# A change to a kernel

A Trainium2 kernel in Tile for eight cores. Each change is traced through the code before it is run; then its result is given, and at the end why.

## The inputs

From the reference program:

~~~python
kernel_name = 'mk_cond_resid_d1_seqx_r4_a0b8fd'
_drawn_inputs = setup_float32
def setup_float32(seed: int=0):
    np.random.seed(seed)
    _w = jnp.asarray
    def _rec_inputs():
        import jax
        import jax.numpy as jnp
        _rk = jax.random.key(0)
        x = -0.000125 + 0.9999 * jax.random.normal(jax.random.fold_in(_rk, 1), (32, 256, 256), jnp.float32)
        _lenS = 256 - jax.random.randint(jax.random.fold_in(_rk, 7), (32,), 0, max(1, 256 // 4) + 1, jnp.int32)
        _lenS2 = 256 - jax.random.randint(jax.random.fold_in(_rk, 8), (32,), 0, max(1, 256 // 4) + 1, jnp.int32)
        cond_1024 = -0.00493535 + 1.00056 * jax.random.normal(jax.random.fold_in(_rk, 11), (32, 256), jnp.float32)
        return (x, cond_1024)
    x, cond_1024 = _rec_inputs()
    def _L0_cond_setup():
        import jax, jax.numpy as jnp
        import numpy as np
        import math
        N, T, D, H = (64, 128, 256, 256)
        key = jax.random.key(0)
        k1, k2, k3, k4 = jax.random.split(key, 4)
        x = jax.random.normal(k1, (N, T, D), dtype=jnp.float32)
        h0 = jax.random.normal(k2, (N, H), dtype=jnp.float32)
        Wx = jax.random.normal(k3, (D, 4 * H), dtype=jnp.float32) / math.sqrt(D)
        Wh = jax.random.normal(k4, (H, 4 * H), dtype=jnp.float32) / math.sqrt(H)
        b = jnp.zeros((4 * H,), dtype=jnp.float32)
        return {'x': x, 'h0': h0, 'Wx': Wx, 'Wh': Wh, 'b': b}
    _L0_cond_all = _L0_cond_setup()
    _L0_cond_in = {k: v for k, v in _L0_cond_all.items() if k in ('Wx', 'Wh', 'b')}
    del _L0_cond_all
    return {'x': x, 'cond_1024': cond_1024, 'L0_cond_Wx': _L0_cond_in['Wx'], 'L0_cond_Wh': _L0_cond_in['Wh'], 'L0_cond_b': _L0_cond_in['b']}
def setup_float32(seed=0):
    import zlib
    import numpy as np
    out = dict(_drawn_inputs(seed))
    spreads = {'L0_cond_b': (0.0, 0.1)}
    factors = {'cond_1024': 4.679}
    for name, (base, spread) in spreads.items():
        noise = np.random.default_rng([zlib.crc32(name.encode()), seed]).standard_normal(out[name].shape)
        drawn = base * np.exp(spread * noise) if base else spread * noise
        out[name] = jnp.asarray(drawn.astype(out[name].dtype))
    for name, factor in factors.items():
        out[name] = (out[name] * factor).astype(out[name].dtype)
    return out
def setup_inputs():
    return {k: jnp.asarray(v).astype(jnp.bfloat16) for k, v in setup_float32(0).items()}
~~~

## The kernel

This version passes the check below.

~~~python
from concourse import mybir
import concourse.bass as bass
from concourse.masks import make_identity
BF = mybir.dt.bfloat16
F32 = mybir.dt.float32
ACT = mybir.ActivationFunctionType
ALU = mybir.AluOpType
ENG = mybir.EngineType
S, L, W = 16, 16, 24
K = W + L
R = 4
NP = L // 2
M = 2
KA, KB = W - 1 - M, K - 1 - M
TOLC, TOLH = 2.0 ** -8, 2.0 ** -6
DIRECT = 2
def input_shard_spec():
    return {
        "x": (("core_a", "core_b", "hbm"), None, None),
        "cond_1024": (("core_a", "core_b", "hbm"), None),
    }
def jof(kk):
    return (kk - W) % L
def sof(kk):
    return max(0, -((kk - W) // L))
CH = {"i": 0, "f": 2, "o": 4, "g": 6}
def kernel(tc, ins, outs):
    nc = tc.nc
    x, cond = ins["x"], ins["cond_1024"]
    wx_d, wh_d, b_d = ins["L0_cond_Wx"], ins["L0_cond_Wh"], ins["L0_cond_b"]
    out = outs[0]
    mm = nc.tensor.matmul
    act = nc.scalar.activation
    tt = nc.vector.tensor_tensor
    with (
        tc.sbuf_pool(name="const", bufs=1) as const,
        tc.sbuf_pool(name="work", bufs=2) as work,
        tc.psum_pool(name="psum", bufs=1) as psum,
    ):
        xsb = const.tile([128, 8, 256], BF, name="xsb")
        wx = const.tile([128, 2, 1024], BF, name="wx")
        wh = const.tile([128, 2, 1024], BF, name="wh")
        bia = const.tile([128, 128], BF, name="bia")
        nc.vector.memset(bia[:], 0.0)
        h0 = const.tile([R, 256], BF, name="h0")
        xo = const.tile([128, NP, 256], BF, name="xo")
        xin = x[:, :, :].flatten().rearrange("(p j d) -> p j d", p=128, j=8)
        nc.sync.dma_start(out=xsb[:, 0:3], in_=xin[:, 0:3])
        nc.sync.dma_start(out=bia[0:8], in_=b_d[:].rearrange("(m p) -> m p", p=128))
        nc.sync.dma_start(out=wx[:], in_=wx_d[:, :].rearrange("(k p) g -> p k g", p=128))
        nc.sync.dma_start(out=h0[:], in_=cond[:, :])
        nc.sync.dma_start(out=wh[:], in_=wh_d[:, :].rearrange("(k p) g -> p k g", p=128))
        nc.sync.dma_start(out=xsb[:, 3:8], in_=xin[:, 3:8])
        xv = x[:, :, :].flatten().rearrange("(q n t d) -> t q n d", q=R * S, t=2, d=256)
        for par in range(2):
            nc.sync.dma_start(out=xo[64 * par:64 * par + 64], in_=xv[par])
        zz = const.tile([128, 384], BF, name="zz")
        nc.vector.memset(zz[:], 0.0)
        warm = const.tile([128, 1], F32, name="warm")
        act(warm[:], zz[:, 0:1], ACT.Sigmoid)
        idt = const.tile([128, 128], BF, name="idt")
        make_identity(nc, idt[:])
        sel = const.tile([128, 8, 64], BF, name="sel")
        nc.gpsimd.memset(sel[:], 0.0)
        nc.gpsimd.affine_select(
            out=sel[:], in_=sel[:], compare_op=ALU.not_equal, fill=1.0, base=0,
            pattern=[[-1, 8], [0, 64]], channel_multiplier=1,
        )
        hB = [const.tile([128, 2, 2, 2, S], BF, name=f"h{u}") for u in range(2)]
        cA = const.tile([128, 2, 2, 2, S], F32, name="cA")
        cc = [cA[:, g] for g in range(2)]
        hS = const.tile([128, 2, 2, 2, S], BF, name="hS")
        cS = const.tile([128, 2, 2, 2, S], F32, name="cS")
        h0T = const.tile([128, 2, R], BF, name="h0T")
        one = const.tile([128, 1], BF, name="one")
        good = const.tile([128, 1], BF, name="good")
        goods = const.tile([128, 8, 1], BF, name="goods")
        flag = const.tile([1, 1], mybir.dt.int32, name="flag")
        xT = const.tile([128, 8, 2, 2, R, S], BF, name="xT")
        xw = [const.tile([128, 8, R, S], BF, name=f"xw{j}") for j in range(L)]
        bbc = const.tile([128, 8, R * S], F32, name="bbc")
        osb = [const.tile([128, 256], BF, name=f"osb{p}") for p in range(NP)]
        every = [const.tile([128, 8, 256], BF, name=f"every{p}") for p in range(NP)]
        nc.vector.memset(cA[:], 0.0)
        nc.vector.memset(one[:], 1.0)
        for u in range(2):
            nc.vector.memset(hB[u][:], 0.0)
        bank = {n: psum.tile([128, 512], F32, name=f"b{n}") for n in ("f0", "f1", "i", "g", "o")}
        pb = [psum.tile([128, 512], F32, name=f"bp{b}") for b in range(2)]
        ob = psum.tile([128, 512], F32, name="bout")
        def gv(g, n):
            b, off = (bank[f"f{g}"], 0) if n == "f" else (bank[n], 64 * g)
            return b[:, off:off + 64].rearrange("p (m r s) -> p m r s", m=2, r=2)
        px = [b[:, 0:256].rearrange("p (m q) -> p m q", m=4) for b in pb]
        def prep_mm(kk, b):
            j = jof(kk)
            for m in range(4 * b, 4 * b + 4):
                for k in range(2):
                    mm(px[b][:, m % 4, :], wx[:, k, m * 128:(m + 1) * 128], xT[:, j % 8, k, j // 8].rearrange("p r s -> p (r s)"), start=(k == 0), stop=(k == 1))
        def prep_ev(kk, b):
            dst = xw[jof(kk)][:, 4 * b:4 * b + 4].rearrange("p m r s -> p m (r s)")
            bb = bbc[:, 4 * b:4 * b + 4]
            if b == 0:
                t = work.tile([128, 4, R * S], F32, name="pe0")
                nc.scalar.copy(t[:], px[0])
                nc.gpsimd.tensor_tensor(out=dst, in0=t[:], in1=bb, op=ALU.add)
            else:
                tt(out=dst, in0=px[1], in1=bb, op=ALU.add)
        def transp(jp, pt):
            for k in range(2):
                mm(pt[:, k * 128:(k + 1) * 128], xsb[:, jp, k * 128:(k + 1) * 128], idt[:], start=True, stop=True)
        def transp_ev(jp, pt, eng):
            src = pt.rearrange("p (k q h) -> p k h q", k=2, h=2)
            dst = xT[:, jp].rearrange("p k h r s -> p k h (r s)")
            if eng == "v":
                nc.vector.tensor_copy(dst, src)
            else:
                nc.scalar.copy(dst, src)
        def dummy(n, dst):
            mm(dst[:, 0:n], zz[:, 0:128], zz[:, 0:n], start=True, stop=True)
        def inj(g, kk, names):
            if kk >= K:
                return
            sg = sof(kk)
            j = jof(kk)
            for n in names:
                c = CH[n]
                dst = gv(g, n)[:, :, :, sg:S]
                if kk < DIRECT:
                    mm(dst, bia[:], sel[:, c:c + 2, 0:2 * (S - sg)], start=True, stop=False)
                    for m in range(2):
                        for k in range(2):
                            mm(gv(g, n)[:, m, :, sg:S], wx[:, k, (c + m) * 128:(c + m + 1) * 128], xT[:, j % 8, k, j // 8, 2 * g:2 * g + 2, 0:S - sg], start=False, stop=(kk == 0 and m == 1 and k == 1))
                else:
                    mm(dst, idt[:], xw[j][:, c:c + 2, 2 * g:2 * g + 2, 0:S - sg], start=True, stop=False)
        def hmm(g, kk, n):
            if kk == 0:
                return
            a = slice(sof(kk), S)
            for m in range(2):
                for k in range(2):
                    c0 = (CH[n] + m) * 128
                    mm(gv(g, n)[:, m, :, a], wh[:, k, c0:c0 + 128], hB[(kk - 1) % 2][:, k, g, :, a], start=False, stop=(k == 1 and m == 1))
        tmp = [dict(), dict()]
        def gate(g, kk, n):
            a = slice(sof(kk), S)
            t = tmp[g][n] = work.tile([128, 2, 2, S], BF if n == "o" else F32, name=f"s{n}{g}")
            act(t[:, :, :, a], gv(g, n)[:, :, :, a], ACT.Tanh if n == "g" else ACT.Sigmoid)
        def tanhc(g, kk):
            a = slice(sof(kk), S)
            t = tmp[g]["t"] = work.tile([128, 2, 2, S], BF, name=f"th{g}")
            act(t[:, :, :, a], cc[g][:, :, :, a], ACT.Tanh)
        def fc(g, kk):
            a = slice(sof(kk), S)
            t = tmp[g]["fc"] = work.tile([128, 2, 2, S], F32, name=f"fc{g}")
            tt(out=t[:, :, :, a], in0=tmp[g]["f"][:, :, :, a], in1=cc[g][:, :, :, a], op=ALU.mult)
        def ig(g, kk):
            a = slice(sof(kk), S)
            t = tmp[g]["ig"] = work.tile([128, 2, 2, S], F32, name=f"ig{g}")
            tt(out=t[:, :, :, a], in0=tmp[g]["i"][:, :, :, a], in1=tmp[g]["g"][:, :, :, a], op=ALU.mult)
        def cadd(g, kk):
            a = slice(sof(kk), S)
            tt(out=cc[g][:, :, :, a], in0=tmp[g]["fc"][:, :, :, a], in1=tmp[g]["ig"][:, :, :, a], op=ALU.add)
        def hout(g, kk):
            a = slice(sof(kk), S)
            tt(out=hB[kk % 2][:, :, g, :, a], in0=tmp[g]["o"][:, :, :, a], in1=tmp[g]["t"][:, :, :, a], op=ALU.mult)
        def out_x(kk):
            q = 64 * (jof(kk) % 2)
            mm(ob[q:q + 64, 0:256], idt[:, q:q + 64], xo[:, jof(kk) // 2], start=True, stop=False, tile_position=(0, q))
        def out_mm(kk):
            q = 64 * (jof(kk) % 2)
            for k in range(2):
                mm(ob[q:q + 64, k * 128:(k + 1) * 128], hB[kk % 2][:, k].rearrange("p g r s -> p (g r s)"), idt[:], start=False, stop=(k == 1), tile_position=(0, q))
        def out_ev(kk):
            p = jof(kk) // 2
            nc.scalar.copy(osb[p][:], ob[:, 0:256])
        AX = mybir.AxisListType
        def check():
            oks = []
            for n, a, b, tol in (("c", cA, cS, TOLC), ("h", hB[KB % 2], hS, TOLH)):
                d = work.tile([128, 8, S - 1], F32, name=f"d{n}")
                m = work.tile([128, 2], F32, name=f"m{n}")
                ok = work.tile([128, 1], F32, name=f"ok{n}")
                av, bv = a[:].rearrange("p a b r s -> p (a b r) s"), b[:].rearrange("p a b r s -> p (a b r) s")
                tt(out=d[:], in0=av[:, :, 0:S - 1], in1=bv[:, :, 1:S], op=ALU.subtract)
                nc.vector.tensor_reduce(out=m[:, 0:1], in_=d[:], op=ALU.max, axis=AX.XY, apply_absolute_value=True)
                nc.vector.tensor_reduce(out=m[:, 1:2], in_=av[:, :, 0:S - 1], op=ALU.max, axis=AX.XY, apply_absolute_value=True)
                nc.vector.scalar_tensor_tensor(out=ok[:], in0=m[:, 1:2], scalar=tol, in1=m[:, 0:1], op0=ALU.mult, op1=ALU.is_ge)
                oks.append(ok)
            tt(out=good[:], in0=oks[0][:], in1=oks[1][:], op=ALU.mult)
        with (
            tc.collective(replica_groups=[list(range(8))], shared_outs=[e[:] for e in every] + [goods[:]], sems=NP + 1) as col,
            tc.manual_schedule(engines={ENG.PE, ENG.Activation, ENG.DVE}),
        ):
            ov = out[:, :, :].flatten().rearrange("(R q j d) -> j q R d", R=8, q=R * S, j=L)
            def send(kk, col=col):
                p = jof(kk) // 2
                n = col.remote_dma_broadcast_einops(every[p][:], osb[p][:], remote_sem=col.sems[p], repeat="R p f -> S p R f")
                col.wait_inc(col.sems[p], n, acquire=[every[p][:]])
                for par in range(2):
                    nc.sync.dma_start(out=ov[2 * p + par], in_=every[p][64 * par:64 * par + 64])
            for i in range(20):
                dummy(128, bank["f0"])
            for jp, e in enumerate("vaa"):
                transp(jp, bank["iog"[jp]][:, 0:256])
                transp_ev(jp, bank["iog"[jp]][:, 0:256], e)
            for b in range(2):
                mm(px[b], bia[:], sel[:, 4 * b:4 * b + 4], start=True, stop=True)
            hp = ob[:, 0:2 * R].rearrange("p (k r) -> p k r", k=2)
            for k in range(2):
                mm(hp[:, k], h0[:, k * 128:(k + 1) * 128], idt[:R, :R], start=True, stop=True)
            for b in range(2):
                nc.vector.tensor_copy(bbc[:, 4 * b:4 * b + 4], px[b])
            nc.vector.tensor_copy(h0T[:], hp)
            for s in range((W - 1) // L + 1):
                for u in range(2):
                    nc.gpsimd.tensor_copy(hB[u][:, :, :, :, s], h0T[:].rearrange("p k (g r) -> p k g r", g=2))
            for i in range(4):
                dummy(128, bank["f0"])
            def gates(g, kk):
                for n in "fig":
                    inj(g, kk, n)
                    hmm(g, kk, n)
                    gate(g, kk, n)
                inj(g, kk, "o")
                hmm(g, kk, "o")
            for kk in range(K):
                pk = kk + 2 if DIRECT <= kk + 2 < L + DIRECT else None
                ek = kk + 1 if DIRECT <= kk + 1 < L + DIRECT else None
                ok = kk - 1 if kk - 1 >= W else None
                tj = kk + 3 if kk + 3 < 8 else None
                gates(0, kk)
                if kk > 0:
                    if ek is not None and ek > DIRECT:
                        prep_ev(ek, 1)
                    if kk - 1 != KB:
                        hout(1, kk - 1)
                fc(0, kk)
                ig(0, kk)
                cadd(0, kk)
                gate(0, kk, "o")
                if tj is not None:
                    transp(tj, ob[:, 0:256])
                    transp_ev(tj, ob[:, 0:256], "a")
                gates(1, kk)
                if ok is not None:
                    out_x(ok)
                    out_mm(ok)
                elif pk is None:
                    dummy(384, ob)
                fc(1, kk)
                ig(1, kk)
                tanhc(0, kk)
                hout(0, kk)
                gate(1, kk, "o")
                if pk is not None:
                    prep_mm(pk, 0)
                    prep_ev(pk, 0)
                    prep_mm(pk, 1)
                if pk == DIRECT:
                    prep_ev(pk, 1)
                cadd(1, kk)
                if ok is not None and jof(ok) % 2 == 1:
                    out_ev(ok)
                    send(ok)
                tanhc(1, kk)
                if kk == KA + 1:
                    nc.gpsimd.tensor_copy(hS[:], hB[KA % 2][:])
                if kk == KA:
                    nc.gpsimd.tensor_copy(cS[:], cA[:])
                if kk == KB:
                    hout(1, kk)
                    check()
                    n = col.remote_dma_broadcast_einops(goods[:], good[:], remote_sem=col.sems[NP], repeat="R p f -> S p R f")
                    col.wait_inc(col.sems[NP], n, acquire=[goods[:]])
            hout(1, K - 1)
            out_x(K - 1)
            out_mm(K - 1)
            out_ev(K - 1)
            send(K - 1)
            mm(pb[0][0:1, 0:8], one[:], goods[:].rearrange("p R f -> p (R f)"), start=True, stop=True)
            with nc.allow_low_precision("a count up to 1024"):
                nc.vector.tensor_reduce(out=flag[:], in_=pb[0][0:1, 0:8], op=ALU.add, axis=AX.X)
        ngood = nc.values_load(flag[0:1, 0:1], min_val=0, max_val=1024, skip_runtime_bounds_check_because="sum of 1024 zeros and ones")
        with tc.If(ngood < 1024):
            hE, cE = hB[(K - 1) % 2], cA
            with tc.For_i(0, S):
                hN = work.tile([128, 2, 2, 2, S], BF, name="hN")
                cN = work.tile([128, 2, 2, 2, S], F32, name="cN")
                nc.vector.tensor_copy(hN[:], hE[:])
                nc.vector.tensor_copy(cN[:], cE[:])
                nc.vector.tensor_copy(hE[:, :, :, :, 0], h0T[:].rearrange("p k (g r) -> p k g r", g=2))
                nc.vector.memset(cE[:, :, :, :, 0], 0.0)
                for a in range(2):
                    nc.vector.tensor_copy(hE[:, a, :, :, 1:S], hN[:, a, :, :, 0:S - 1])
                    nc.vector.tensor_copy(cE[:, a, :, :, 1:S], cN[:, a, :, :, 0:S - 1])
                for kk in range(W, K):
                    for g in range(2):
                        for n in "figo":
                            inj(g, kk, n)
                            hmm(g, kk, n)
                            gate(g, kk, n)
                        fc(g, kk)
                        ig(g, kk)
                        cadd(g, kk)
                        tanhc(g, kk)
                        hout(g, kk)
                    out_x(kk)
                    out_mm(kk)
                    if jof(kk) % 2 == 1:
                        out_ev(kk)
            with tc.collective(replica_groups=[list(range(8))], shared_outs=[e[:] for e in every], sems=NP) as col:
                for kk in range(W + 1, K, 2):
                    send(kk, col)
~~~

## The check

Each version is built for the chip and then run in the instruction-level simulator with its race detector on. The run must end, and the outputs must be finite and agree with the reference within bounds. A version can fail by a data race, a semaphore race, a deadlock, NaN or inf, wrong values, a read of memory that it has not written, or a refusal by the build. The simulator fills memory that was never written with NaN and refuses most reads of bytes that still belong to an earlier tile. Tile gives a tile its slot at its first write; tiles of one tag take their slots in the order in which the code first writes them, while other ready work may be reordered; a deadlock over slots is found when the kernel is built. The race detector takes semaphore waits and drains, with what follows from them, as order. Queue order serves between TensorE's matmuls and transposes, except in the row-tile case below; on another engine it does not order a compute instruction's write after an earlier compute instruction's read, whatever the distance. It also counts as data races, when nothing orders them, two engines on one PSUM bank and 32-partition quadrant, reads included; two matmuls from different row tiles of one tiling mode into one bank and quadrant; and two Pool instructions in which different Q7 cores both read or both write the same 16 partitions, the cores being counted from each operand's start partition. A wait on an engine's compute instruction covers its earlier compute instructions. Most reads of SBUF or PSUM bytes last written under another tensor's name are refused, padding included.

## Change 1, to the kernel above

~~~diff
--- before.py
+++ after.py
@@ -6,7 +6,7 @@
 ACT = mybir.ActivationFunctionType
 ALU = mybir.AluOpType
 ENG = mybir.EngineType
-S, L, W = 16, 16, 24
+S, L, W = 16, 16, 6
 K = W + L
 R = 4
 NP = L // 2
~~~

### Trace

1. The single hunk sets `W` from 24 to 6. By derivation `K` goes from 40 to 22, `KA` from 21 to 3 and `KB` from 37 to 19. `jof` and `sof` change for every step, as do the seeding range `(W-1)//L+1`, the span of `ok`, and the fallback loop `range(W, K)`. No tile shape, bank, semaphore count or pool tag changes.

2. The indices by hand. `jof(kk) = (kk-6) % 16` gives kk=0→10, 1→11, 2→12, 3→13, 4→14, 5→15, 6→0, and kk=21→15. `sof` is 1 for kk 0..5 (floor of a negative over 16 is -1) and 0 from kk=6. Previously kk=0 gave j=8, so j%8 equalled kk%8.

3. Are the lanes seeded properly? `range((5)//16+1)` is `range(1)`, so only column s=0 of both `hB` buffers receives h0. Lane 0 first becomes active at kk=6, where `hmm` reads `hB[1][..., 0:16]`. Lanes 1..15 begin at kk=0, where `hmm` returns early. `cA` is zeroed by memset. Steps before 6 write only `1:S`, so column 0 keeps h0. Seeding holds.

4. Check snapshots: `cS` is copied at kk=3, after `cadd(1, 3)`. `hS` is copied at kk=4 from `hB[1]`, after the deferred `hout(1, 3)` and before step 5 overwrites it. `KB`=19 is also odd, so the comparison uses `hB[1]`, with `hout(1, 19)` issued ahead of `check()`. Parities match.

5. Direct injection reads `xT[:, j % 8, k, j // 8, ...]`. The preamble, `for jp, e in enumerate("vaa")`, writes xT slots 0, 1, 2. At kk=0, j=10 reads slot 2, half 1: written. At kk=1, j=11 reads slot 3. That slot is written by `transp_ev(tj, ...)` at kk=0, with `tj = kk + 3 = 3`. The dependency is in code order, so this closes too.

6. Is prepared injection equally covered? At kk=0, `pk = kk + 2 = 2`, satisfying `DIRECT <= 2 < 18`. `prep_mm(2, 0)` computes j=12 and reads `xT[:, 4, k, 1]`. The writers of slot 4 are the preamble (slots 0..2 only) and `transp_ev(tj, ...)` at kk=1, where tj=4. At kk=0 the loop has transposed only slot 3. The read therefore precedes slot 4's only write in code order.

7. Could another line fill those bytes first? `xT` is a `const` tile with its own name. The memsets cover `bia`, `zz`, `sel`, `cA`, `one` and `hB`, not `xT`. The slot of the whole tile exists from the preamble's writes, so allocation does not stop the read. Could the later transpose run ahead? It is traced after the read of the same bytes, so Tile holds it back as a write after a read; PE, Activation and DVE are also under `tc.manual_schedule`. The bytes are unwritten when the matmul takes them.

8. Further trips: kk=1, pk=3, j=13 reads slot 5, written at kk=2. kk=2, pk=4, j=14 reads slot 6, written at kk=3. kk=3, pk=5, j=15 reads slot 7, written at kk=4. All four are one step early. From kk=4, pk=6 reads slot 0, which exists. In the old numbering pk=2 gave j=10, slot 2, already transposed; the shift of j%8 by 2 is what breaks the order.

9. The consequence: the moving operand in `prep_mm(2, 0)` holds the simulator's NaN fill. It passes into `px[0]`, then through `nc.scalar.copy(t[:], px[0])` and the Pool add into `xw[12]`. Injection at kk=2 then spreads it through the gates. The first event is the read itself.

10. Remaining places: `out_x` on `ob` starts at kk=7, and the last `transp(tj, ob...)` is at kk=4, so they do not meet. `xw[12..15]` are reused at kk 18..21 and have a producer, although a spoiled one. `dummy(384, ob)` is never reached, since `pk` becomes None only at kk=16, when `ok` is set. A shorter warm-up alone would be caught by the flag and the fallback.

11. Weighing: the early reads of slots 4..7 are certain on every schedule, and the first occurs in trip kk=0. The forecast is a read of never-written `xT` bytes, which would surface as NaN if the simulator reported only the values.

Verdict before the run: it reads memory that it has not written, or goes out of bounds (chance of passing: 2 in 100).

### Result

The version read memory that it had not written, or went out of bounds.

~~~text
concourse.bass_interp.WorkerFailure: Worker process crashed during simulation: 1 (exit code 1), 2 (exit code 1), 3 (exit code 1), 4 (exit code 1), 5 (exit code 1), 6 (exit code 1), 7 (exit code 1), 8 (exit code 1)
Worker 1 raised RuntimeError: Attempt to read data for sbuf tensor xT_142 (id: 26) accessed memory that's uninitialized
(The other workers' errors are in this exception's `raised`, and on stderr.)
~~~

## Trying a fix

Step 6 found this fault, and step 8 its repetitions: the `xT_142` bytes of the message are in `xT` slot 4, transposed one trip after `prep_mm` reads it. A repair can transpose in consumption order, so that both the preamble and `tj` take the slot `jof(step) % 8`, not the step number.

~~~diff
--- before.py
+++ after.py
@@ -203,6 +203,6 @@
                 dummy(128, bank["f0"])
             for jp, e in enumerate("vaa"):
-                transp(jp, bank["iog"[jp]][:, 0:256])
-                transp_ev(jp, bank["iog"[jp]][:, 0:256], e)
+                transp(jof(jp) % 8, bank["iog"[jp]][:, 0:256])
+                transp_ev(jof(jp) % 8, bank["iog"[jp]][:, 0:256], e)
             for b in range(2):
                 mm(px[b], bia[:], sel[:, 4 * b:4 * b + 4], start=True, stop=True)
@@ -229,5 +229,5 @@
                 ek = kk + 1 if DIRECT <= kk + 1 < L + DIRECT else None
                 ok = kk - 1 if kk - 1 >= W else None
-                tj = kk + 3 if kk + 3 < 8 else None
+                tj = jof(kk + 3) % 8 if kk + 3 < 8 else None
                 gates(0, kk)
                 if kk > 0:
~~~

The preamble now fills slots 2, 3, 4 and trips 0 to 4 fill 5, 6, 7, 0, 1, so every `prep_mm` and direct injection finds its slot written. The new risk is that the four-step warm-up misses `TOLC` or `TOLH`, so the `If` fallback runs for the first time. Its parities and `xw` producers hold by hand; its loop and second collective are the remaining doubt. A pass is likelier than not. Chance of passing: 83 in 100.

The patched version passed the check.

The run confirms that each slot is now written before its reads, and the outputs agree with the reference. It does not show whether the `If` fallback ran, nor was the patched version run on a chip. The patch cures the order and keeps `W` = 6. Preamble slots 3 and 4 now wait for the `xsb[:, 3:8]` load, issued after `wh`.

## Why change 1 failed

The rule is that a slot must be transposed before the first matmul that reads it, be it a prefetch or a direct injection. The loop wrote slots by step number, while the reader takes `jof(kk) % 8`. With `W` = 24, a multiple of the 8 slots, the two numbers were equal, which protected these lines.

A chip would be harmed (not run): the matmuls take whatever SBUF held, and the wrong `xw[12]` to `xw[15]` also feed kk 18 to 21, whose results are output. The fallback injects the same tiles, so it would not repair them.

The trace in hindsight. Step 6 decided it, and step 8's three further pairs recount correctly, as do the `jof` and `sof` values, `KA` = 3 and `KB` = 19.

The result bears out step 7: no other write filled those bytes before the read. The NaN path in step 9 was not run, since the simulator refused the read. Step 10 left the shorter warm-up to the flag and the fallback. The patched version passed with `W` = 6, so the outputs hold at this length, though the result does not tell which of the two paths gave them.

To carry over. When a warm-up length that also enters a modular buffer index is changed, recompute for the first trips which slot each prefetch reads and which trip writes it; here `W` = 6 made trip 0 read slot 4 when slots 0 to 3 were filled, while a multiple of the 8 slots makes it read slot 2.
